# A change to a kernel

A Trainium2 kernel in raw Bass. Each change is traced through the code before it is run; then its result is given, and at the end why.

## The inputs

From the reference program:

~~~python
kernel_name = 'mk_flamingo_gated_d1_seqx_r4_4389c5'
~~~

The reference program's inputs, by name, type and shape:

~~~text
x: float32 [8, 256, 256]
ctx_1024: float32 [8, 256, 256]
mask_BxS2_bf1: bool [8, 256]
mask_BxSxS2_bf1: bool [8, 256, 256]
g_xattn: float32 [1]
g_ffn: float32 [1]
L0_xattn_Wq: float32 [256, 256]
L0_xattn_Wk: float32 [256, 256]
L0_xattn_Wv: float32 [256, 256]
L0_xattn_Wo: float32 [256, 256]
L0_xattn_bo: float32 [256]
L0_ffn_clip_x: float32 [1]
L0_ffn_clip_down: float32 [1]
L0_ffn_w_gate: float32 [704, 256]
L0_ffn_w_up: float32 [704, 256]
L0_ffn_w_down: float32 [256, 704]
~~~

## The kernel

This version passes the check below. Parts that the changes do not touch are left out, as marked.

~~~python
from contextlib import ExitStack
import concourse.bass as bass
from concourse import mybir
P = 128
ALU = mybir.AluOpType
ACT = mybir.ActivationFunctionType
AX = mybir.AxisListType
F32 = mybir.dt.float32
BF16 = mybir.dt.bfloat16
U8 = mybir.dt.uint8
RMAX = bass.bass_isa.ReduceOp.max
RADD = bass.bass_isa.ReduceOp.add
MAGIC = 12582912.0
# ... lines 14 to 16 left out
class Chain:
    def __init__(self, engine, sem):
        self.engine, self.sem, self.base, self.n = engine, sem, 0, 0
    def then(self, instruction):
        instruction.then_inc(self.sem, 1)
        self.n += 1
        return self.base + self.n
    def wait(self):
        self.engine.wait_ge(self.sem, self.base + self.n)
    def step(self, instruction):
        self.then(instruction)
        self.wait()
    def loop(self, i, per_iteration):
        self.before = self.base + self.n
        self.per = per_iteration
        self.base, self.n = self.before + i * per_iteration, 0
    def end(self, iterations):
        assert self.n == self.per, (self.n, self.per)
        self.base, self.n = self.before + iterations * self.per, 0
def flamingo_block(nc, x, ctx_in, mask_rows, mask_full, g_xattn, g_ffn, Wq, Wk, Wv, Wo, bo,
                   clip_x, clip_down, w_gate, w_up, w_down, out):
    B, S, E = x.shape
    I = w_gate.shape[0]
    H = 16
    D = E // H
    EC = E // P
    QC = S // P
    NT = B * QC
    T = B * S
    IC = -(-I // P)
# ... lines 47 to 54 left out
    NCH = 4
    CW = T // NCH
    CT = CW // P
    SCALE = float(D) ** -0.5
    assert E == 2 * P and S == 2 * P and D == 16 and CW == 512 and UNITS == 8
    scratch = nc.dram_tensor("qk_parts", (B, 2, 3, E, S), BF16).ap()
# ... lines 61 to 63 left out
    with ExitStack() as stack:
# ... lines 65 to 70 left out
        x_rows = sb("x_rows", [P, NT, E])
        w_t = sb("w_t", [P, 4, EC, E])
        v_all = sb("v_all", [P, NT, E])
        v_cur = sb("v_cur", [P, 2, QC, H, 2 * D])
        mask_u8 = sb("mask_u8", [P, NT, S], U8)
        mask_bias = sb("mask_bias", [P, NT, S], BF16)
        wgu_rows = sb("wgu_rows", [P, 2, IC, E])
        wd_rows = sb("wd_rows", [P, EC, I])
        wgu_b = sb("wgu_b", [P, 2, IC, E], BF16)
        wd_b = sb("wd_b", [P, EC, I], BF16)
        wgu_t = sb("wgu_t", [P, 2, EC, IC * P], BF16)
        wd_t = sb("wd_t", [P, IC, E], BF16)
# ... lines 83 to 85 left out
        tg_bo = sb("tg_bo", [P, E])
        wd_scale = sb("wd_scale", [P, E])
        wd_diag = sb("wd_diag", [P, EC, P])
        neg_max = sb("neg_max", [P, 2, QC, H])
        max_f = sb("max_f", [HH, 2, S])
        max_parts = sb("max_parts", [HH, 2, 2, S], BF16)
# ... lines 92 to 99 left out
        mv2 = sb("mv2", [P, NT, 2])
        rs2 = sb("rs2", [P, NT])
# ... lines 102 to 104 left out
        mask_all = sb("mask_all", [P, 1])
        full_rows = sb("full_rows", [P, 1], mybir.dt.int32)
        pad_u8 = sb("pad_u8", [NT, P], U8)
        pad_f = sb("pad_f", [NT, P])
        magic = sb("magic", [P, 1])
        minus_masked = sb("minus_masked", [P, 1])
        poison = sb("poison", [P, NT])
        gate_x = sb("gate_x", [P, NT])
        w_amax = sb("w_amax", [P, 2 * IC + EC])
        w_scale = sb("w_scale", [P, 2 * IC + EC])
        w_inv = sb("w_inv", [P, 2 * IC + EC])
        w_scale_x = sb("w_scale_x", [P, 2 * IC])
        h_max = sb("h_max", [P, NCH * IC])
        x_shift = sb("x_shift", [P, NT])
        big = sb("big", [P, IC * T])
        words = 2 * H * S // 2
        q_st = big[:, 0:words].bitcast(BF16).rearrange("p (a h s) -> p a h s", a=2, h=H)
        k_st = big[:, words:2 * words].bitcast(BF16).rearrange("p (a h s) -> p a h s", a=2, h=H)
        ctx_rows = big[:, 2 * words:2 * words + 2 * QC * E].rearrange("p (a c e) -> p a c e", a=2, c=QC)
        p_buf = big[:, 2 * words:2 * words + 4 * 2 * QC * S].rearrange("p (n a c s) -> p n a c s", n=4, a=2, c=QC)
        h_all = big[:, :].rearrange("p (c t) -> p c t", c=IC)
        arena = sb("arena", [P, 8192])
        used = [0]
        def part(size, first=False):
            used[0] = size if first else used[0] + size
            assert used[0] <= 8192
            return arena[:, used[0] - size:used[0]]
        w_rows = part(4 * EC * E, True).rearrange("p (w c e) -> p w c e", w=4, c=EC)
        xn = part(2 * QC * E).rearrange("p (a c e) -> p a c e", a=2, c=QC)
        xn_t = part(2 * EC * S).rearrange("p (a n) -> p a n", a=2)
        ctx_t = part(2 * EC * S).rearrange("p (a n) -> p a n", a=2)
        parts = part(2 * 2 * 3 * EC * S // 2).bitcast(BF16).rearrange("p (a w k n) -> p a w k n", a=2, w=2, k=3)
        resid = sb("resid", [P, 2, 2, EC * S])
        o_t = part(2 * S, True).rearrange("p (a s) -> p a s", a=2)
# ... lines 139 to 150 stand in the diff
        bank_o = pb("bank_o", [P, 512])
        bank_m = pb("bank_m", [P, 512])
        spare = (bank_o, bank_m)
        x_in = [sem(f"x_in{p}") for p in range(2)]
        c_in = [sem(f"c_in{p}") for p in range(2)]
        w_in = [sem(f"w_in{w}") for w in range(4)]
        ffn_w_in, mask_in, small_in = sem("ffn_w_in"), sem("mask_in"), sem("small_in")
        parts_out = [sem(f"parts_out{p}") for p in range(2)]
        stack_in = [[sem(f"stack_in{p}{h}") for h in range(2)] for p in range(2)]
        max_in = [sem(f"max_in{h}") for h in range(2)]
        stored = sem("stored")
        idents, consts, ones_rows = sem("idents"), sem("consts"), sem("ones_rows")
        w_tr, w_ready = sem("w_tr"), sem("w_ready")
        tanhs, tg_ready, sig_ready = sem("tanhs"), sem("tg_ready"), sem("sig_ready")
        mask_ready, pad_ready = sem("mask_ready"), sem("pad_ready")
        gate_ready, carrier = sem("gate_ready"), sem("carrier")
        all_ready, full_counted, full_ready = sem("all_ready"), sem("full_counted"), sem("full_ready")
        stats_done, rstd_done, xn_ready = sem("stats_done"), sem("rstd_done"), sem("xn_ready")
        xt_done, ct_done = sem("xt_done"), sem("ct_done")
        xn_t_ready, ctx_t_ready = sem("xn_t_ready"), sem("ctx_t_ready")
        q_done, k_done, v_done = sem("q_done"), sem("k_done"), sem("v_done")
        hi_done, mid_done, lo_done = sem("hi_done"), sem("mid_done"), sem("lo_done")
        res_done = sem("res_done")
        v_stored = sem("v_stored")
        w_scaled, w_rounded, w_whole = sem("w_scaled"), sem("w_rounded"), sem("w_whole")
        wq_tr, wq_ready = sem("wq_tr"), sem("wq_ready")
        diag_ready, diag_done, wd_scale_ready = sem("diag_ready"), sem("diag_done"), sem("wd_scale_ready")
        a_done, max_done = sem("a_done"), sem("max_done")
        mt_done, mf_done, mp_done = sem("mt_done"), sem("mf_done"), sem("mp_done")
        s_done, exp_done = sem("s_done"), sem("exp_done")
        v_ready = sem("v_ready")
        pv_done, ot_done = sem("pv_done"), sem("ot_done")
        ot_tr, nrm_done = sem("ot_tr"), sem("nrm_done")
        at_tr, at_done = sem("at_tr"), sem("at_done")
# ... lines 185 to 188 left out
        poison_sum, x_over_scale = sem("poison_sum"), sem("x_over_scale")
        xq_ready, xq_tr, xq_t_ready = sem("xq_ready"), sem("xq_tr"), sem("xq_t_ready")
        gate_done, up_done, silu_done, h_done = sem("gate_done"), sem("up_done"), sem("silu_done"), sem("h_done")
        pad_zero, h_scale_ready = sem("pad_zero"), sem("h_scale_ready")
        y_rounded, y_free, hq_ready = sem("y_rounded"), sem("y_free"), sem("hq_ready")
        down_done, y_scaled, out_ready = sem("down_done"), sem("y_scaled"), sem("out_ready")
        dve_chain, pool_chain = sem("dve_chain"), sem("pool_chain")
        G, CLIP, TG, EXPC, SIG = (scal[:, n:n + 2] for n in (0, 2, 4, 6, 8))
        AMAX, S_X, INV_X, HMAX, S_H, INV_H, OUT_S, PSUM_, PALL, TMP, TMP2 = (scal[:, n:n + 1] for n in range(10, 21))
        block = stack.enter_context(nc.Block())
        def tiles(b):
            return slice(QC * b, QC * b + QC) if isinstance(b, int) else bass.ds(b * QC, QC)
        def tile(t):
            return slice(t, t + 1) if isinstance(t, int) else bass.ds(t, 1)
        def alone(engine):
            engine.sem_inc(carrier, 1)
        def pairs(engine, first, last, step):
            with engine.Fori(0, (last - first + 1) // 2) as i:
# ... lines 207 to 209 left out
        def _(sp):
            def w_load(n, w):
                sp.dma_start(w_rows[:, n], w.rearrange("(c p) e -> p c e", p=P)).then_inc(w_in[n], 16)
            def x_load(b):
                if b >= 2:
                    sp.wait_ge(x_in[b % 2], 16 * (b // 2))
                sp.dma_start(x_rows[:, tiles(b)], x_dram[:, tiles(b)]).then_inc(x_in[b % 2], 16)
# ... lines 217 to 234 left out
            def stack_load(b, p, half):
                h = slice(HH * half, HH * half + HH)
# ... lines 237 to 263 left out
            def step(b, p, i=None, ahead=True, after=True):
                max_rows(b, p, 1)
                if after:
                    sp.wait_ge(s_done, UNITS * b + UNITS // 2)
                    stack_load(b + 2, p, 0)
                if ahead:
                    max_rows(b + 1, 1 - p, 0)
                if after:
                    sp.wait_ge(s_done, UNITS * b + UNITS)
                    stack_load(b + 2, p, 1)
# ... lines 274 to 277 left out
            step(7, 1, ahead=False, after=False)
            with sp.Fori(0, B) as b:
                sp.wait_ge(out_ready, b + 1)
                sp.dma_start(out_dram[:, tiles(b)], x_rows[:, tiles(b)]).then_inc(stored, 16)
            sp.wait_ge(stored, 16 * B)
        @block.gpsimd
        def _(pool):
# ... lines 285 to 295 left out
            def rstd(y, var, v, t, out):
                alone(pool)
                chain.step(pool.tensor_scalar(v, var, EPS, None, ALU.add))
                chain.step(pool.tensor_tensor(y, v, minus_half[:], ALU.pow))
                chain.step(pool.tensor_tensor(t, v, y, ALU.mult))
                chain.step(pool.tensor_tensor(v, t, y, ALU.mult))
                alone(pool)
                chain.step(pool.tensor_scalar(t, v, -0.5, 1.5, ALU.mult, ALU.add))
                alone(pool)
                return pool.tensor_tensor(out, y, t, ALU.mult)
# ... lines 306 to 308 left out
            def lo_parts(b, p):
                for w in range(2):
                    pool.wait_ge(mid_done, 2 * b + w + 1)
                    pool.tensor_tensor(parts[:, p, w, LO[w]], resid[:, p, w], parts[:, p, w, MID[w]],
                                       ALU.subtract).then_inc(lo_done, 1)
# ... lines 314 to 322 left out
            with pool.Fori(0, 2) as i:
# ... lines 324 to 326 left out
            chain.end(2)
# ... lines 328 to 331 left out
            def max_split(b, half):
# ... lines 333 to 335 left out
                pool.tensor_tensor(max_parts[:, half, 1], max_f[:, half], max_parts[:, half, 0],
                                   ALU.subtract).then_inc(mp_done, 1)
            def second_rstd(b):
                pool.wait_ge(row_done, b + 1)
                rstd(newton[:, 2], mv2_now[:, :, 1], newton[:, 0], newton[:, 1], rs2[:, tiles(b)]).then_inc(rs2_ready, 1)
            def step(b, p, i=None, first=False, ahead=True):
                if not first:
                    pool.wait_ge(max_in[1], 32 * b)
                max_split(b, 1)
                pool.tensor_tensor(x_rows[:, tiles(b)], x_rows[:, tiles(b)],
                                   tg_bo[:].unsqueeze(1).to_broadcast([P, QC, E]), ALU.add
                                   ).then_inc(x_res_ready, 1)
                if ahead:
                    if not first:
                        pool.wait_ge(pv_done, GROUPS * b)
                    v_copy(b + 1, 1 - p)
                    pool.wait_ge(max_in[0], 32 * (b + 1))
                    max_split(b + 1, 0)
                if not first:
                    second_rstd(b - 1)
# ... lines 356 to 362 left out
            pool.wait_ge(v_stored, B + 1)
# ... lines 364 to 367 left out
            with pool.Fori(0, 3) as i:
# ... lines 369 to 371 left out
            chain.end(3)
            step(7, 1, ahead=False)
# ... lines 374 to 377 left out
            pool.memset(h_all[ILAST:P, IC - 1], 0.0).then_inc(pad_zero, 1)
# ... lines 379 to 381 left out
            with pool.Fori(0, B) as b:
                pool.wait_ge(y_scaled, b + 5)
                pool.tensor_tensor(x_rows[:, tiles(b)], x_rows[:, tiles(b)], v_all[:, tiles(b)], ALU.add
                                   ).then_inc(out_ready, 1)
        @block.scalar
        def _(act):
# ... lines 388 to 400 left out
            act.activation(EXPC, CLIP, ACT.Exp, scale=-1.0).then_inc(tanhs, 1)
# ... lines 402 to 414 left out
            def project(b, p, j, ahead=True):
# ... lines 416 to 420 left out
                for w in range(2):
                    act.wait_ge(res_done, 2 * b + w + 3)
                    act.activation(parts[:, p, w, MID[w]], resid[:, p, w], ACT.Copy).then_inc(mid_done, 1)
                    if w == 0:
                        act.wait_ge(v_done, b + 1)
                        act.activation(v_all[:, tiles(b)], bank_o[:].rearrange("p (c e) -> p c e", c=QC), ACT.Copy
                                       ).then_inc(v_stored, 1)
                if ahead:
# ... lines 429 to 436 left out
            act.activation(mask_bias[:], mask_u8[:], ACT.Identity, scale=MASKED, bias=minus_masked[:]
                           ).then_inc(mask_ready, 1)
            def max_copy(b, half, start=False):
# ... lines 440 to 442 left out
                act.activation(max_f[:, half], bank_m[0:HH, 0:S], ACT.Copy).then_inc(mf_done, 1)
# ... lines 444 to 446 left out
            def round_weights(first, last):
                for rows, n, r in weight_pieces[first:last]:
                    act.activation(rows, rows, ACT.Identity, scale=w_inv[0:r, n:n + 1], bias=magic[0:r]
# ... lines 450 to 459 left out
            project(6, 0, 3, ahead=False)
            round_weights(10, 14)
            project(7, 1, 3, ahead=False)
            def exp(b, u, start):
# ... lines 464 to 466 left out
                act.activation(p_buf[:, u % 4], bank_b[:, 2 * (u % 2):2 * (u % 2) + 2].rearrange(
                    "p a (c s) -> p a c s", c=QC), ACT.Exp, scale=SCALE).then_inc(exp_done, 1)
            def ot_copy(b, g, start=False):
# ... lines 470 to 472 left out
                act.activation(o_t[:, g % 2], bank_o[:, 0:S], ACT.Copy).then_inc(ot_done, 1)
# ... lines 474 to 477 left out
            def ffn_weights(n):
# ... lines 479 to 484 left out
                                   bank[:, 0:2 * EC * P].rearrange("p (k f) -> p k f", k=EC)[:, :, 0:w],
                                   ACT.Copy).then_inc(wq_ready, 1)
                elif n < 9:
                    c = 2 * (n - 6)
                    w = 2 if n < 8 else 1
                    act.activation(wd_t[:, c:c + w], bank[:, 0:w * E].rearrange("p (c e) -> p c e", c=w),
                                   ACT.Copy).then_inc(wq_ready, 1)
                else:
                    act.activation(wd_t[0:ILAST, IC - 1], bank[0:ILAST, 0:E], ACT.Copy).then_inc(wq_ready, 1)
            def step(b, p, i=None, first=False, ahead=True):
                for u in range(UNITS):
                    exp(b, u, first)
                    if u == 0:
                        if not first:
                            ot_copy(b - 1, 3)
                        max_copy(b, 1, first)
                    if u == 2:
                        ot_copy(b, 0, first)
                        if not first:
                            att_copy(b - 1)
                    if u == 4:
                        ot_copy(b, 1, first)
                        if ahead:
                            max_copy(b + 1, 0)
                    if u == 6:
                        ot_copy(b, 2)
                    if not ahead and u >= 4:
                        ffn_weights(2 * (u - 4))
                        ffn_weights(2 * (u - 4) + 1)
            step(0, 0, first=True)
            pairs(act, 1, 6, step)
            step(7, 1, ahead=False)
            ot_copy(7, 3)
            ffn_weights(8)
# ... lines 519 to 535 stand in the diff
                    act.wait_ge(gate_done, u + 1)
# ... lines 537 to 558 stand in the diff
            chain = Chain(dve, dve_chain)
            dve.memset(v_cur[:, :, :, :, D:2 * D], 1.0).then_inc(consts, 1)
# ... lines 561 to 567 stand in the diff
                alone(dve)
                for c in range(QC):
                    chain.then(dve.bn_stats(stats1[:, p, c], x_rows[:, tile(b * QC + c)]))
                chain.wait()
                alone(dve)
                for c in range(QC):
                    done = dve.bn_aggr(mv1[:, p, c], stats1[:, p, c])
                done.then_inc(stats_done, 1)
            def normalise(b, p):
                dve.wait_ge(rstd_done, b + 1)
                for c in range(QC):
                    done = dve.tensor_scalar(xn[:, p, c], x_rows[:, tile(b * QC + c)].squeeze(1),
                                             mv1[:, p, c, 0:1], rs1[:, p, c:c + 1], ALU.subtract, ALU.mult)
                done.then_inc(xn_ready, 1)
            def ctx_copy(b, p):
                dve.wait_ge(ct_done, b + 1)
                dve.tensor_copy(ctx_t[:, p], bank_b[:, 2 + p]).then_inc(ctx_t_ready, 1)
            def maxima(b, p, h, bank):
                dve.wait_ge(a_done, H * b + h + 1)
                dve.tensor_reduce(neg_max[:, p, :, h], bank.rearrange("p (c s) -> p c s", c=QC),
                                  axis=AX.X, op=ALU.max, negate=True).then_inc(max_done, 1)
            def project(b, p, j, xs=True, st=True, heads=None):
                if xs:
                    normalise(b + 2, p)
                if st:
                    stats(b + 3, 1 - p, j + 1 + p)
                for w in range(2):
                    dve.wait_ge(hi_done, 2 * b + w + 1)
                    dve.tensor_tensor(resid[:, p, w], bank_a[:, w], parts[:, p, w, HI[w]], ALU.subtract
                                      ).then_inc(res_done, 1)
                    if heads:
                        maxima(0, 0, heads[w], bank_m[:])
                if heads:
                    maxima(0, 0, heads[2], bank_m[:])
# ... lines 602 to 605 left out
            def mask_sums(n):
                t = bass.ds(n * (NT // 4), NT // 4)
                chain.then(dve.tensor_reduce(mask_sum[:, t], mask_u8[:, t], axis=AX.X, op=ALU.add))
            def weight_amax(g):
                chain.then(dve.tensor_reduce(w_amax[:, bass.ds(g * IC, IC - 1)], wgu_rows[:, tile(g), 0:IC - 1].squeeze(1),
                                             axis=AX.X, op=ALU.max, apply_absolute_value=True))
                chain.then(dve.tensor_reduce(w_amax[0:ILAST, bass.ds(g * IC + (IC - 1), 1)],
                                             wgu_rows[0:ILAST, tile(g), IC - 1].squeeze(1),
                                             axis=AX.X, op=ALU.max, apply_absolute_value=True))
            chain.step(dve.memset(w_amax[:], 1.0))
            chain.then(dve.memset(h_max[:], 0.0))
# ... lines 617 to 626 left out
            with dve.Fori(0, 2) as i:
# ... lines 628 to 633 left out
            chain.end(2)
            chain.wait()
# ... lines 636 to 638 left out
            chain.step(dve.tensor_scalar(w_scale[:], w_amax[:], 1.0 / QMAX, None, ALU.mult))
            dve.reciprocal(w_inv[:], w_scale[:]).then_inc(w_scaled, 1)
            project(5, 1, 2, st=False, heads=range(4, 8))
            dve.wait_ge(tanhs, 2)
            dve.tensor_scalar(tg_bo[:], tg_bo[:], TG[:, 0:1], None, ALU.mult).then_inc(tg_ready, 1)
            chain.step(dve.tensor_scalar(EXPC, EXPC, 1.0, None, ALU.add))
            chain.then(dve.reciprocal(SIG, EXPC))
# ... lines 646 to 648 left out
            chain.step(dve.tensor_scalar(poison[:], poison[:], 0.0, None, ALU.mult))
            dve.tensor_reduce(PSUM_, poison[:], axis=AX.X, op=ALU.add).then_inc(poison_sum, 1)
            dve.tensor_scalar(gate_x[:], poison[:], TG[:, 0:1], None, ALU.add).then_inc(gate_ready, 1)
# ... lines 652 to 655 left out
            def reciprocals(b, g):
                dve.wait_ge(ot_tr, GROUPS * b + g + 1)
                chain.then(dve.reciprocal(rec[:, g % 2], rows[:, :, :, D]))
            def divide(b, p, g):
                chain.wait()
                dve.tensor_tensor(att[:, p, :, 4 * D * g:4 * D * (g + 1)].rearrange("p c (h d) -> p c h d", h=4),
                                  rows[:, :, :, 0:D],
                                  rec[:, g % 2].unsqueeze(3).to_broadcast([P, QC, 4, D]), ALU.mult
                                  ).then_inc(nrm_done, 1)
            def residual(b):
                dve.wait_ge(x_res_ready, b + 1)
                dve.wait_ge(wo_done, b + 1)
                for c in range(QC):
                    t = tile(b * QC + c)
                    done = dve.scalar_tensor_tensor(x_rows[:, t].squeeze(1), bank_m[:, c * E:(c + 1) * E],
                                                    gate_x[:, t], x_rows[:, t].squeeze(1), ALU.mult, ALU.add)
                done.then_inc(x2_done, 1)
            def row_stats(b, c):
                dve.wait_ge(x2_done, b + 1)
                alone(dve)
                chain.then(dve.bn_stats(stats2[:, c], x_rows[:, tile(b * QC + c)]))
            def row_means(b):
                chain.wait()
                dve.wait_ge(rs2_ready, b + 1)
                alone(dve)
                for c in range(QC):
                    chain.then(dve.bn_aggr(mv2_now[:, c], stats2[:, c]))
            def centre(b):
                chain.wait()
                chain.then(dve.tensor_copy(mv2[:, tiles(b)], mv2_now[:]))
                for c in range(QC):
                    chain.then(dve.tensor_scalar(centred[:, c], x_rows[:, tile(b * QC + c)].squeeze(1),
                                                 mv2_now[:, c, 0:1], None, ALU.subtract))
            def row_maxima(b):
                chain.wait()
                dve.tensor_reduce(row_max[:, tiles(b)], centred[:], axis=AX.X, op=ALU.max, apply_absolute_value=True
                                  ).then_inc(row_done, 1)
            def whole_weights(u):
                ranges = ((wgu_b[:, :, 0:IC - 1], wgu_rows[:, :, 0:IC - 1]),
                          (wgu_b[0:ILAST, :, IC - 1], wgu_rows[0:ILAST, :, IC - 1]), (wd_b[:], wd_rows[:]))
                if u == 0:
                    dve.wait_ge(w_rounded, 2 * IC + EC)
                    for whole, rounded in ranges:
                        chain.then(dve.tensor_scalar(whole, rounded, -MAGIC, None, ALU.add))
                if u == 2:
                    chain.wait()
# ... lines 702 to 704 left out
                if u == 3:
                    for c in range(EC):
                        done = dve.tensor_scalar(wd_diag[:, c], ident_f[:], w_scale[:, 2 * IC + c:2 * IC + c + 1],
                                                 None, ALU.mult)
                    done.then_inc(diag_ready, 1)
            def step(b, p, first=False, ahead=True):
                before = not first
                for u in range(UNITS):
                    if u == 0 and before:
                        reciprocals(b - 1, 2)
                    if u == 2 and before:
                        reciprocals(b - 1, 3)
                    if u == 4 and before:
                        residual(b - 1)
                    if u == 5 and before:
                        row_stats(b - 1, 0)
                    if u == 6:
                        if before:
                            row_means(b - 1)
                        reciprocals(b, 0)
                    if u == 7:
                        reciprocals(b, 1)
                    if ahead:
                        maxima(b + 1, 1 - p, 2 * u, bank_a[:, 0])
                    if u == 0 and before:
                        divide(b - 1, 1 - p, 2)
                    if u == 2 and before:
                        divide(b - 1, 1 - p, 3)
                    if u == 5 and before:
                        row_stats(b - 1, 1)
                    if u == 6:
                        divide(b, p, 0)
                        if before:
                            centre(b - 1)
                    if u == 7:
                        divide(b, p, 1)
                    if ahead:
                        maxima(b + 1, 1 - p, 2 * u + 1, bank_a[:, 1])
                    if not ahead:
                        whole_weights(u)
                if before:
                    row_maxima(b - 1)
            step(0, 0, first=True)
            with dve.Fori(0, 3) as i:
                chain.loop(i, 22)
                step(i * 2 + 1, 1)
                step(i * 2 + 2, 0)
            chain.end(3)
            step(7, 1, ahead=False)
            for g in (2, 3):
                reciprocals(7, g)
                divide(7, 1, g)
            residual(7)
            for c in range(QC):
                row_stats(7, c)
            row_means(7)
            centre(7)
            row_maxima(7)
            dve.wait_ge(rs2_ready, B + 1)
            dve.wait_ge(row_done, B)
            chain.step(dve.tensor_tensor(row_max[:], row_max[:], rs2[:], ALU.mult))
            dve.tensor_reduce(TMP, row_max[:], axis=AX.X, op=ALU.max).then_inc(amax_part, 1)
            dve.wait_ge(diag_done, 1)
            dve.tensor_copy(wd_scale[:], bank_o[:, 0:E]).then_inc(wd_scale_ready, 1)
            def quant_scale(amax, sigmoid, scale, inverse):
                chain.step(dve.tensor_scalar(scale, amax, sigmoid, 1.0 / QMAX, ALU.mult, ALU.mult))
                chain.step(dve.reciprocal(inverse, scale))
            dve.wait_ge(amax_all, 2)
            chain.step(dve.tensor_tensor(AMAX, AMAX, PALL, ALU.add))
# ... lines 774 to 790 stand in the diff
                r, u = (P if c < IC - 1 else ILAST), n * IC + c
# ... lines 792 to 798 stand in the diff
                    dve.wait_ge(silu_done, u + 4)
                    dve.scalar_tensor_tensor(h_all[0:r, c, bass.ds(n * CW, CW)], up_banks[c % 3][0:r],
                                             w_scale_x[0:r, IC + c:IC + c + 1], silu[0:r, c % 3],
# ... lines 802 to 817 stand in the diff
            quant_scale(HMAX, SIG[:, 1:2], S_H, INV_H)
            chain.step(dve.tensor_scalar(OUT_S, S_H, TG[:, 1:2], None, ALU.mult)
# ... lines 820 to 830 stand in the diff
                for b in (2 * n, 2 * n + 1):
                    dve.wait_ge(down_done, b + 1)
                    dve.tensor_tensor(v_all[:, tiles(b)], bank_b[:, b % 4].rearrange("p (c e) -> p c e", c=QC),
                                      wd_scale[:].unsqueeze(1).to_broadcast([P, QC, E]), ALU.mult
                                      ).then_inc(y_scaled, 1)
            whole(0)
            for n in range(1, NCH):
                whole(n)
                scale_down(n - 1)
            scale_down(NCH - 1)
        @block.tensor
        def _(pe):
            mm, tr = nc.tensor.matmul, nc.tensor.transpose
            pe.wait_ge(idents, 4)
            def weight_tr(n):
                pe.wait_ge(w_in[n], 16)
                for k in range(EC):
                    for f in range(EC):
                        done = tr(spare[n % 2][:, k * E + f * P:k * E + (f + 1) * P],
                                  w_rows[:, n, f, k * P:(k + 1) * P], ident_f[:])
                done.then_inc(w_tr, 1)
            def x_tr(b, p, j):
                pe.wait_ge(xn_ready, b + 1)
                for k in range(EC):
                    for c in range(QC):
                        done = tr(bank_b[:, p, k * S + c * P:k * S + (c + 1) * P],
                                  xn[:, p, c, k * P:(k + 1) * P], ident_f[:])
                done.then_inc(xt_done, 1)
                pe.wait_ge(c_in[p], 16 * j + 16)
                for k in range(EC):
                    for c in range(QC):
                        done = tr(bank_b[:, 2 + p, k * S + c * P:k * S + (c + 1) * P],
                                  ctx_rows[:, p, c, k * P:(k + 1) * P], ident_f[:])
                done.then_inc(ct_done, 1)
# ... lines 865 to 872 left out
            def early_scores(h):
# ... lines 874 to 879 left out
                for c in range(QC):
                    to = bank_m[:, c * S:(c + 1) * S]
# ... lines 882 to 884 left out
            def project(b, p, j, ahead=True, heads=None):
                for w, (src, ready, done) in enumerate(((xn_t, xn_t_ready, q_done), (ctx_t, ctx_t_ready, k_done))):
                    pe.wait_ge(ready, b + 1)
                    pe.wait_ge(res_done, 2 * b + w + 1)
                    for f in range(EC):
                        for k in range(EC):
                            last = mm(bank_a[:, w, f * S:(f + 1) * S], w_t[:, w, k, f * P:(f + 1) * P],
                                      src[:, p, k * S:(k + 1) * S], start=(k == 0), stop=(k == EC - 1))
# ... lines 893 to 895 left out
                pe.wait_ge(v_stored, b + 1)
                for c in range(QC):
                    for k in range(EC):
                        last = mm(bank_o[:, c * E:(c + 1) * E], ctx_t[:, p, k * S + c * P:k * S + (c + 1) * P],
# ... lines 900 to 903 left out
                if ahead:
# ... lines 905 to 914 left out
            with pe.Fori(0, 2) as i:
# ... lines 916 to 924 left out
            pe.wait_ge(v_stored, 7)
# ... lines 926 to 930 left out
            project(6, 0, 3, ahead=False, heads=range(8, 12))
            project(7, 1, 3, ahead=False, heads=range(12, 16))
            pe.wait_ge(ones_rows, 1)
            def ffn_weights(n):
# ... lines 935 to 948 left out
                else:
                    cs = ((0, 1), (2, 3), (4,), (5,))[n - 6]
                    for a, c in enumerate(cs):
                        r = P if c < IC - 1 else ILAST
                        for f in range(EC):
                            done = tr(bank[0:r, a * E + f * P:a * E + (f + 1) * P],
                                      wd_b[:, f, c * P:c * P + r], ident_b[:])
                done.then_inc(wq_tr, 1)
            def attend(masked):
                def scores_for_max(b, p, j, h, start=False):
# ... lines 959 to 962 left out
                    for c in range(QC):
                        to = bank_a[:, h % 2, c * S:(c + 1) * S]
                        done = mm(to, q_st[0:KR, p, h, c * P:(c + 1) * P], k_st[0:KR, p, h], start=True,
                                  stop=not masked)
                        if masked:
                            done = mm(to, ident_b[:], mask_bias[:, tile(b * QC + c)].squeeze(1), start=False, stop=True)
                    done.then_inc(a_done, 1)
                def scores_for_exp(b, p, h, start=False):
# ... lines 971 to 975 left out
                    for k in range(QC):
                        to = bank_b[:, h % 4, k * S:(k + 1) * S]
                        done = mm(to, k_st[0:KM, p, h, k * P:(k + 1) * P], q_st[0:KM, p, h], start=True,
                                  stop=not masked)
                        for c in range(QC if masked else 0):
                            done = mm(to[:, c * P:(c + 1) * P],
                                      mask_bias[:, tile(b * QC + c), k * P:(k + 1) * P].squeeze(1), ident_b[:],
# ... lines 983 to 985 left out
                def product_with_v(b, p, g, start=False):
# ... lines 987 to 991 left out
                    for k in range(QC):
                        for n in range(4):
                            h = 4 * g + n
                            done = mm(bank_o[n * 2 * D:(n + 1) * 2 * D, 0:S], v_cur[:, p, k, h],
# ... lines 996 to 1004 left out
                def att_tr(b, p, used):
                    pe.wait_ge(*used)
                    for f in range(EC):
                        for c in range(QC):
                            done = tr(bank_m[:, f * S + c * P:f * S + (c + 1) * P],
# ... lines 1010 to 1012 left out
                def project_out(b, used):
                    pe.wait_ge(*used)
                    pe.wait_ge(at_done, b + 1)
                    for c in range(QC):
                        for f in range(EC):
                            done = mm(bank_m[:, c * E:(c + 1) * E], att_t[:, f, c * P:(c + 1) * P], w_t[:, 3, f],
# ... lines 1019 to 1021 left out
                def step(b, p, j, used, first=False, ahead=True):
                    for u in range(UNITS):
                        for h in (2 * u, 2 * u + 1):
                            scores_for_exp(b, p, h, first)
                            if ahead:
                                scores_for_max(b + 1, 1 - p, j + p, h)
                        if u == 0 and not first:
                            product_with_v(b - 1, 1 - p, 3)
                        if u in (2, 4, 6):
                            product_with_v(b, p, u // 2 - 1, first and u == 2)
                        if u == 0:
                            used = max_tr(b, p, 1, used)
                        if u == 1 and not first:
                            used = back_tr(b - 1, 3, used)
                        if u == 2 and not first:
                            used = att_tr(b - 1, 1 - p, used)
                        if u == 3 and not first:
                            used = project_out(b - 1, used)
                        if u == 4 and ahead:
                            used = max_tr(b + 1, 1 - p, 0, used)
                        if u >= 5:
                            used = back_tr(b, u - 5, used)
                        if not ahead and u >= 4:
                            ffn_weights(2 * (u - 4))
                            ffn_weights(2 * (u - 4) + 1)
                    return used
                pe.wait_ge(res_done, 2 * B + 2)
                pe.wait_ge(v_stored, B + 1)
                used = step(0, 0, 0, (mf_done, 1), first=True)
                with pe.Fori(0, 3) as i:
# ... lines 1052 to 1054 left out
                used = step(7, 1, 3, (nrm_done, GROUPS * 7 - 1), ahead=False)
# ... lines 1056 to 1059 left out
                used = att_tr(7, 1, used)
                used = project_out(7, used)
                return used
            pe.wait_ge(full_ready, 1)
            full = pe.value_load(full_rows[0:1, 0:1], min_val=0, max_val=P * S)
            with pe.If(full == P * S):
                used = attend(False)
            with pe.Else():
                attend(True)
            pe.wait_ge(*used)
            pe.wait_ge(diag_ready, 1)
            mm(bank_o[:, 0:E], ones_f[:], wd_diag[:].rearrange("p c e -> p (c e)"), start=True, stop=True
               ).then_inc(diag_done, 1)
            pe.wait_ge(wq_ready, 10)
            pe.wait_ge(wd_scale_ready, 1)
            def xq_transpose(n):
                pe.wait_ge(xq_ready, n + 1)
                bank = bank_m[:].bitcast(BF16)
                for k in range(EC):
                    for t in range(CT):
                        done = tr(bank[:, k * CW + t * P:k * CW + (t + 1) * P], xq_b[:, t, k * P:(k + 1) * P],
                                  ident_b[:])
                done.then_inc(xq_tr, 1)
            xq_transpose(0)
            up_banks = (bank_b[:, 3], bank_a[:, 0], bank_a[:, 1])
            def gate_up(n, ahead=True):
                pe.wait_ge(xq_t_ready, n + 1)
                for c in range(IC):
                    r, u = (P if c < IC - 1 else ILAST), n * IC + c
                    for g, (to, free, done) in enumerate(((bank_b[0:r, c % 3], silu_done, gate_done),
                                                          (up_banks[c % 3][0:r], h_done, up_done))):
                        pe.wait_ge(free, u + 1)
                        alone(pe)
                        for k in range(EC):
# ... lines 1094 to 1100 stand in the diff
            gate_up(NCH - 1, ahead=False)
# ... lines 1102 to 1110 stand in the diff
                                      start=(f == 0), stop=(f == IC - 1))
                    last.then_inc(down_done, 1)
            pe.wait_ge(pad_zero, 2)
            pairs(pe, 0, 3, down)
_INS = ['x', 'ctx_1024', 'mask_BxS2_bf1', 'mask_BxSxS2_bf1', 'g_xattn', 'g_ffn', 'L0_xattn_Wq', 'L0_xattn_Wk',
        'L0_xattn_Wv', 'L0_xattn_Wo', 'L0_xattn_bo', 'L0_ffn_clip_x', 'L0_ffn_clip_down', 'L0_ffn_w_gate',
        'L0_ffn_w_up', 'L0_ffn_w_down']
def kernel(**inputs):
    import numpy as _np
    import concourse.bacc as _bacc
    from concourse import mybir as _mybir
    from concourse.bass_utils import run_bass_kernel_spmd as _run
    nc = _bacc.Bacc("TRN2", target_bir_lowering=False, num_devices=1)
    arrays, args = {}, []
    for name in _INS:
        a = _np.ascontiguousarray(inputs[name])
        if a.dtype == _np.bool_:
            a = a.view(_np.uint8)
        arrays[f"in_{name}"] = a
        args.append(nc.dram_tensor(f"in_{name}", a.shape, _mybir.dt.from_np(a.dtype), kind="ExternalInput").ap())
    shape = inputs['x'].shape
    out = nc.dram_tensor("out_0", shape, _mybir.dt.float32, kind="ExternalOutput").ap()
    flamingo_block(nc, *args, out)
    r = _run(nc, [arrays], core_ids=[0])
    return r.results[0]["out_0"]
~~~

## The check

Each version is built for the chip and then run in the instruction-level simulator with its race detector on. The run must end, and the outputs must be finite and agree with the reference within bounds. A version can fail by a data race, a semaphore race, a deadlock, NaN or inf, wrong values, a read of memory that it has not written, or a refusal by the build. The simulator fills memory that was never written with NaN and refuses most reads of bytes that still belong to an earlier tile.

## Change 1, to the kernel above

~~~diff
--- before.py
+++ after.py
@@ -139,12 +139,12 @@
         att = part(2 * QC * E).rearrange("p (a c e) -> p a c e", a=2, c=QC)
         att_t = part(EC * S).rearrange("p (c s) -> p c s", c=EC)
         centred = part(QC * E).rearrange("p (c e) -> p c e", c=QC)
-        xq = part(CT * E, True).rearrange("p (t e) -> p t e", t=CT)
+        xq = part(2 * CT * E, True).rearrange("p (a t e) -> p a t e", a=2, t=CT)
         xq_b = part(CT * E // 2).bitcast(BF16).rearrange("p (t e) -> p t e", t=CT)
         xq_t = part(EC * T // 2).bitcast(BF16).rearrange("p (c t) -> p c t", c=EC)
         silu = part(3 * CW).rearrange("p (a t) -> p a t", a=3)
         h_round = wgu_rows[:].rearrange("p g c e -> p (g c e)").rearrange(
-            "p (a c t) -> p a c t", a=2, c=IC)
+            "p (a c t) -> p a c t", a=CT, c=IC)
         hq = part(IC * T // 2, True).bitcast(BF16).rearrange("p (c t) -> p c t", c=IC)
         bank_a = pb("bank_a", [P, 2, 512])
         bank_b = pb("bank_b", [P, 4, 512])
@@ -519,17 +519,15 @@
             ffn_weights(9)
             att_copy(7)
             act.wait_ge(scale_ready, 1)
-            def over_scale(n):
-                for t in range(CT):
-                    done = act.activation(xq[:, t], x_rows[:, tile(n * CT + t)].squeeze(1), ACT.Identity,
-                                          scale=rs2[:, tile(n * CT + t)], bias=x_shift[:, tile(n * CT + t)])
-                done.then_inc(x_over_scale, 1)
+            def over_scale(n, t, a=0):
+                return act.activation(xq[:, a, t], x_rows[:, tile(n * CT + t)].squeeze(1), ACT.Identity,
+                                      scale=rs2[:, tile(n * CT + t)], bias=x_shift[:, tile(n * CT + t)])
             def xq_copy(n):
                 act.wait_ge(xq_tr, n + 1)
                 act.activation(xq_t[:, :, bass.ds(n * CW, CW)],
                                bank_m[:].bitcast(BF16).rearrange("p (k t) -> p k t", k=EC), ACT.Copy
                                ).then_inc(xq_t_ready, 1)
-            def silus(n, ahead=True):
+            def silus(n, copy=True, scale=False):
                 for c in range(IC):
                     u = n * IC + c
                     r = P if c < IC - 1 else ILAST
@@ -537,22 +535,28 @@
                     act.wait_ge(h_done, u + 1)
                     act.activation(silu[0:r, c % 3], bank_b[0:r, c % 3], ACT.Silu,
                                    scale=w_scale_x[0:r, c:c + 1]).then_inc(silu_done, 1)
-                    if c == 0 and ahead:
-                        act.wait_ge(xq_ready, n + 1)
-                        over_scale(n + 1)
-                    if c == 4 and ahead:
+                    if scale and c == 0:
+                        act.wait_ge(xq_ready, n + 2)
+                    if scale and c < CT:
+                        done = over_scale(n + 2, c)
+                        if c == CT - 1:
+                            done.then_inc(x_over_scale, 1)
+                    if c == 1 and copy:
                         xq_copy(n + 1)
-            over_scale(0)
+            for t in range(CT):
+                done = over_scale(1, t, 1)
+            done.then_inc(x_over_scale, 1)
             xq_copy(0)
-            with act.Fori(0, NCH - 1) as n:
-                silus(n)
-            silus(NCH - 1, ahead=False)
+            with act.Fori(0, 2) as n:
+                silus(n, scale=True)
+            silus(2)
+            silus(3, copy=False)
             act.wait_ge(h_scale_ready, 1)
             with act.Fori(0, NCH) as n:
-                for q in range(2):
-                    b = n * 2 + q
-                    act.wait_ge(y_free, b + 1)
-                    act.activation(h_round[:, q], h_all[:, :, bass.ds(b * S, S)], ACT.Identity,
+                for q in range(CT):
+                    t = n * CT + q
+                    act.wait_ge(y_free, t + 1)
+                    act.activation(h_round[:, q], h_all[:, :, bass.ds(t * P, P)], ACT.Identity,
                                    scale=INV_H, bias=magic[:]).then_inc(y_rounded, 1)
         @block.vector
         def _(dve):
@@ -561,7 +565,7 @@
             dve.memset(minus_masked[:], -MASKED).then_inc(consts, 1)
             dve.memset(magic[:], MAGIC).then_inc(consts, 1)
             dve.memset(ones_f[:], 1.0).then_inc(consts, 1)
-            for s, n in ((res_done, 2), (v_stored, 1), (h_done, 3), (y_free, 2), (y_scaled, 4)):
+            for s, n in ((res_done, 2), (v_stored, 1), (h_done, 3), (y_free, CT), (y_scaled, 4)):
                 dve.sem_inc(s, n)
             def stats(b, p, j):
                 dve.wait_ge(x_in[p], j * 16 + 16)
@@ -774,17 +778,22 @@
             quant_scale(AMAX, SIG[:, 0:1], S_X, INV_X)
             chain.step(dve.tensor_scalar(rs2[:], rs2[:], INV_X, None, ALU.mult))
             dve.scalar_tensor_tensor(x_shift[:], mv2[:, :, 0], -1.0, rs2[:], ALU.mult, ALU.mult).then_inc(scale_ready, 1)
-            chain.step(dve.tensor_scalar(w_scale_x[:], w_scale[:, 0:2 * IC], S_X, None, ALU.mult))
-            def quantise(n):
-                dve.wait_ge(x_over_scale, n + 1)
-                if not isinstance(n, int):
-                    dve.wait_ge(xq_tr, n)
-                chain.then(dve.tensor_scalar(xq_b[:], xq[:], MAGIC, MAGIC, ALU.add, ALU.subtract))
-            def clip(n):
+            def quantise(n, a=0):
+                dve.wait_ge(xq_tr, n)
+                dve.wait_ge(x_over_scale, n)
+                chain.then(dve.tensor_scalar(xq_b[:], xq[:, a], MAGIC, MAGIC, ALU.add, ALU.subtract))
+            def clip():
                 chain.wait()
                 dve.tensor_scalar(xq_b[:], xq_b[:], QMAX, -QMAX - 1, ALU.min, ALU.max).then_inc(xq_ready, 1)
-            quantise(0)
-            clip(0)
+            for t in range(CT):
+                chain.then(dve.tensor_scalar(xq[:, 0, t], x_rows[:, t], mv2[:, t, 0:1], rs2[:, t:t + 1],
+                                             ALU.subtract, ALU.mult))
+            chain.wait()
+            chain.then(dve.tensor_scalar(xq_b[:], xq[:, 0], MAGIC, MAGIC, ALU.add, ALU.subtract))
+            clip()
+            chain.then(dve.tensor_scalar(w_scale_x[:], w_scale[:, 0:2 * IC], S_X, None, ALU.mult))
+            quantise(1, 1)
+            clip()
             up_banks = (bank_b[:, 3], bank_a[:, 0], bank_a[:, 1])
             dve.wait_ge(pad_zero, 2)
             def h_maximum(n, c):
@@ -792,7 +801,7 @@
                 dve.wait_ge(h_done, u + 4)
                 chain.then(dve.tensor_reduce(h_max[0:r, tile(u)], h_all[0:r, c, bass.ds(n * CW, CW)], axis=AX.X, op=ALU.max,
                                              apply_absolute_value=True))
-            def products(n, ahead=True):
+            def products(n, ahead=False):
                 for c in range(IC):
                     r, u = (P if c < IC - 1 else ILAST), n * IC + c
                     dve.wait_ge(up_done, u + 1)
@@ -802,16 +811,17 @@
                                              ALU.mult, ALU.mult).then_inc(h_done, 1)
                     if c:
                         h_maximum(n, c - 1)
-                    if ahead and c == 1:
-                        quantise(n + 1)
-                    if ahead and c == 2:
-                        clip(n + 1)
+                    if ahead and c == IC - 2:
+                        quantise(n + 2)
+                    if ahead and c == IC - 1:
+                        clip()
                 h_maximum(n, IC - 1)
-            with dve.Fori(0, NCH - 1) as n:
+            with dve.Fori(0, 2) as n:
                 chain.loop(n, IC + 1)
-                products(n)
-            chain.end(NCH - 1)
-            products(NCH - 1, ahead=False)
+                products(n, ahead=True)
+            chain.end(2)
+            products(2)
+            products(3)
             chain.wait()
             dve.tensor_reduce(TMP2, h_max[:], axis=AX.X, op=ALU.max).then_inc(amax_part, 1)
             dve.wait_ge(amax_all, 3)
@@ -820,11 +830,11 @@
                        )
             dve.tensor_scalar(wd_scale[:], wd_scale[:], OUT_S, None, ALU.mult).then_inc(h_scale_ready, 1)
             def whole(n):
-                for b in (2 * n, 2 * n + 1):
-                    t = slice(b * S, (b + 1) * S)
-                    dve.wait_ge(y_rounded, b + 1)
-                    dve.tensor_scalar(hq[:, :, t], h_round[:, b % 2], -MAGIC, None, ALU.add).then_inc(y_free, 1)
-                    dve.wait_ge(y_free, b + 3)
+                for i in range(n * CT, (n + 1) * CT):
+                    t = slice(i * P, (i + 1) * P)
+                    dve.wait_ge(y_rounded, i + 1)
+                    dve.tensor_scalar(hq[:, :, t], h_round[:, i % CT], -MAGIC, None, ALU.add).then_inc(y_free, 1)
+                    dve.wait_ge(y_free, i + CT + 1)
                     dve.tensor_scalar(hq[:, :, t], hq[:, :, t], QMAX, -QMAX - 1, ALU.min, ALU.max
                                       ).then_inc(hq_ready, 1)
             def scale_down(n):
@@ -1094,7 +1104,7 @@
                             last = mm(to, wgu_t[:, g, k, c * P:c * P + r], xq_t[:, k, bass.ds(n * CW, CW)],
                                       start=(k == 0), stop=(k == EC - 1))
                         last.then_inc(done, 1)
-                    if ahead and c == 3:
+                    if ahead and c == 0:
                         xq_transpose(n + 1)
             with pe.Fori(0, NCH - 1) as n:
                 gate_up(n)
@@ -1102,9 +1112,9 @@
             def down(n, p, i=None):
                 for q in range(2):
                     b = n * 2 + q
-                    pe.wait_ge(hq_ready, b + 1)
                     pe.wait_ge(y_scaled, b + 1)
                     for c in range(QC):
+                        pe.wait_ge(hq_ready, b * QC + c + 1)
                         for f in range(IC):
                             last = mm(bank_b[:, 2 * p + q, c * E:(c + 1) * E],
                                       hq[:, f, bass.ds(b * S + c * P, P)], wd_t[:, f],
~~~

### Trace

1. The hunks in order.
   - Arena: `xq` doubles to `2 * CT * E`, so `xq_b`, `xq_t` and `silu` move up. `h_round` becomes `a=CT`.
   - ACT: `over_scale(n, t, a)` is per tile, the `silus` flags change, the prologue fills chunk 1 in slot 1, and rounding runs in 16 pieces of P columns.
   - `y_free` is seeded with CT.
   - DVE: `quantise` and `clip` are rewritten, chunk 0 is scaled on DVE, and `w_scale_x` moves. `products` does chunk n+2 at c = IC-2 and IC-1, and its loop has 2 trips.
   - `whole` uses 4 pieces per chunk.
   - PE: `xq_transpose(n + 1)` moves to c == 0, and `down` waits `hq_ready` per c.

2. Space. CT = 512/128 = 4, and `cs` ends at c = 5, so IC = 6. In arena words, `xq` is 0..2048, `xq_b` 2048..2560, `xq_t` 2560..4608 and `silu` 4608..6144, inside 8192. `h_round` has 2*6*256 = 3072 words = 4*6*128. The shapes fit.

3. Do the larger `xq` and moved `xq_b` hit live data? The attention views in that range are `o_t` (0..512), `att`, `att_t` and `centred`. PE reads of the first three precede `wo_done`, which DVE awaits in `residual(7)`. `centred` is read by `row_maxima`, and `dve.wait_ge(row_done, B)` follows it. ACT writes `xq[:, 1]` after `scale_ready`, which DVE raises later than both. Closed.

4. Chunk 0 on DVE: `xq[:, 0, t]` = (`x_rows` - mean) * `rs2`, which equals x*rs2 - mean*rs2, the value ACT used to form. `rs2` was scaled under `chain.step`, `x_rows` was waited through `x2_done` in `row_stats(7)`, and `mv2` was finished by a later `chain.wait()`. The operands are [P, E] with two [P, 1] scalars of F32, which DVE accepts. `chain.wait()` precedes the read of `xq[:, 0]`. Closed.

5. `w_scale_x`. Formerly `chain.step(dve.tensor_scalar(w_scale_x[:], ...))` completed before `quantise(0)`, so the first `xq_ready` implied it. Now the order is `clip()` (`xq_ready` = 1), then `chain.then(... w_scale_x ...)`, then `quantise(1, 1)`, then `clip()` with its `chain.wait()` (`xq_ready` = 2). Which wait covers the first ACT reader, `scale=w_scale_x[0:r, c:c + 1]` at n = 0, c = 0?
   - ACT waits `gate_done` >= 1 and `h_done` >= 1. The latter is met by the early seed of 3.
   - `gate_done` 1 comes from PE `gate_up(0)`, c = 0, which waits `xq_t_ready` >= 1 and `silu_done` >= 1. DVE's later wait of `silu_done` >= u + 4 shows that semaphore carries a seed of 3, and no DVE work after `clip` enters it.
   - `xq_t_ready` 1 is ACT's `xq_copy(0)` after `xq_tr` >= 1, from `xq_transpose(0)` after `xq_ready` >= 1.
   - That increment is on the first `clip`, issued before the write of `w_scale_x`.
   - ACT's earlier waits are `scale_ready`, also before the write, and `xq_tr`.
   So no semaphore path leads from the write to this read. The new `act.wait_ge(xq_ready, n + 2)` would cover it, but stands after the `activation` in the same trip. The Trainium skill's architecture page says engines run in parallel and synchronise only through semaphores. DVE normally has time to finish during transposes, copy and matmul, but timing is not an order.

6. Does the race extend further? From c = 1, ACT has passed `xq_ready` >= 2, and that `clip` waited for the chain including `w_scale_x`. DVE's own `products` reads come after the same wait. Only the first silu is unordered.

7. Double buffering. `over_scale(2)` writes `xq[:, 0]` after `xq_ready` >= 2, past the chunk 0 read. `over_scale(3)` waits `xq_ready` >= 3, whose `clip` waited for `quantise(2)`'s read. `x_over_scale` goes 1 (prologue), 2 (n = 0, c = 3) and 3 (n = 1), matching the waits of `quantise` 1, 2 and 3. `xq_b` is rewritten only after `xq_tr` >= n, the transposes of chunk n-1. No overwrite remains here.

8. Deadlock? At n = 0, PE after c = 0 needs `xq_ready` 2, raised before `products`. ACT at c = 1 then gets `xq_tr` 2. DVE at c = 4 raises `h_done` before waiting `x_over_scale` >= 2, which ACT gives at c = 3. At n = 1, PE needs `xq_ready` 3 from DVE's c = 5 of n = 0. The last transpose, chunk 3, needs `xq_ready` 4 from `products(1)`. `bank_m` is rewritten after PE waited `xq_t_ready` n+1, so the earlier copy has read it. No cycle.

9. Chain counts: each loop trip has 6 `h_maximum` and 1 `quantise`, 7 = IC + 1, and `chain.end(2)` matches two trips.

10. Down path. `y_free` starts at 4. ACT piece t waits t+1, so piece 4 needs DVE's first read of slot 0. DVE piece i raises `y_free` to i+5 and waits i + CT + 1 = i+5 before clipping. `hq_ready` reaches 16, and the last PE wait is 7*2+1+1 = 16. Each wait covers the P columns that matmul reads. `hq` over `xq`, `xq_t` and `silu` follows `amax_all` after the last product. Consistent.

11. Weighing: space, buffers, counts and progress hold. The one gap is the first `Silu` reading `w_scale_x` with no wait following its write, which a detector following semaphore order reports. The forecast is a data race, with values likely right by timing if it were not reported.

Verdict before the run: it fails with a data race (chance of passing: 14 in 100).

### Result

The version failed with a data race.

~~~text
RaceCondition: Single-core race (core 0)
READ(w_scale_x) without proper synchronization with prior op WRITE(w_scale_x) which is DVE instruction #395, but this READ is only synchronized with DVE instructions through #394.
Prior Instruction I-2247 : DVE TensorScalarPtr out=[dt.float32@w_scale_x_set:[[12, 128], [1, 12]]] in=[dt.float32@w_scale_set:[[14, 128], [1, 12]], dt.float32@scal_set+11:[[24, 128], [1, 1]]] op0=AluOpType.mult reverse0=False op1=AluOpType.bypass reverse1=False apply_transpose=False is_tensor_scalar_addr=False is_scalar_tensor_tensor=False is_tensor_tensor_scan=False negate_second_output=False  update:S[dve_chain]++1
Current Instruction I-1270 : ACT Activation wait:S[h_done]>=R[Activation_tmp_1266] out=[dt.float32@arena_set+4608:[[8192, 128], [1, 512]]] in=[dt.float32@bank_b_set:[[2048, 128], [1, 512]], 0, dt.float32@w_scale_x_set:[[12, 128], [1, 1]], 0] func=ActivationFunctionType.Silu  update:S[silu_done]++1
~~~

## Trying a fix

Step 5 found this: DVE #395 writes `w_scale_x`; ACT's `Silu` I-1270 is ordered only through #394, the first `clip`. Waiting for `xq_ready` >= 2 before `silus` supplies the order and leaves the write behind that `clip`, as the change intends.

~~~diff
--- before.py
+++ after.py
@@ -548,4 +548,5 @@
             done.then_inc(x_over_scale, 1)
             xq_copy(0)
+            act.wait_ge(xq_ready, 2)
             with act.Fori(0, 2) as n:
                 silus(n, scale=True)
~~~

The second `clip` waits for the chain, so `xq_ready` 2 follows the `w_scale_x` write. It needs only `xq_tr` 1 and `x_over_scale` 1, both free of any silu, so the new wait closes no cycle. `xq_ready` 3 needs later silus and comes after the wait. No space or count changes. A second fault hidden in the loops or the down path remains the main risk, a modest one given the traced counts. Chance of passing: 88 in 100.

The patched version passed the check.

The run confirms that the added wait orders the first `Silu` after the write, and shows no second fault; the patched version was not run on a chip. The patch cures the fault. It gives up the overlap of that `Silu` with the quantising and clipping of chunk 1, which the scale alone does not need. Returning the write to its former place ahead of chunk 0 would also order it, but undo its move.

## Why change 1 failed

The rule, from the architecture page of the Trainium skill, is that engines are ordered only through semaphores. In the kernel before the change, `chain.step` finished the write before `quantise(0)`, so the first `xq_ready` implied it. On a chip nothing orders the pair in the failing version either, so the scale can be read before it is written; the PE and ACT work in between makes it unlikely.

The trace in hindsight. Step 5 decided it, and it holds. Step 6 rightly confines the gap to the first `Silu`: its words "ACT has passed `xq_ready` >= 2" hold at n = 0 through `act.wait_ge(xq_ready, n + 2)`, which stands after the c = 0 `Silu` and before that of c = 1; `xq_copy(1)` comes only after the c = 1 `Silu`. Recounted: arena offset 4608 for `silu`, 7 chain increments a trip, `hq_ready` 16 and the `y_free` wait for 5 at piece 0 agree with the code. The seed of 3 on `silu_done` in step 5 and the place of `wo_done` in step 3 rest on left-out lines. The patched version settles the doubts on double buffering, deadlock and the down path for the simulator.

To carry over. When a finished write is moved past the increment that released its reader on another engine, trace the reader's waits back and check that one of them still follows the write, seeded semaphore values included.
